# A change to a kernel

A Trainium2 kernel in raw Bass. Each change is traced through the code before it is run; then its result is given, and at the end why.

## The inputs

From the reference program:

~~~python
kernel_name = 'mk_decoder_preln_d2_seqx_r4_ca5b38'
~~~

The reference program's inputs, by name, type and shape:

~~~text
x: float32 [8, 112, 512]
ctx_2048: float32 [8, 375, 512]
mask_Bx1xSxS_fk0: float32 [8, 1, 112, 112]
mask_BxS2_bk0: bool [8, 375]
L0_attn_Wq: float32 [512, 32, 64]
L0_attn_bq: float32 [32, 64]
L0_attn_Wk: float32 [512, 8, 64]
L0_attn_bk: float32 [8, 64]
L0_attn_Wv: float32 [512, 8, 64]
L0_attn_bv: float32 [8, 64]
L0_attn_Wo: float32 [32, 64, 512]
L0_attn_bo: float32 [512]
L0_attn_sinks: float32 [32]
L0_xattn_Wq: float32 [512, 512]
L0_xattn_Wk: float32 [512, 512]
L0_xattn_Wv: float32 [512, 512]
L0_xattn_Wo: float32 [512, 512]
L0_xattn_gate: float32 [1, 32, 1, 1]
L0_ffn_router_logits: float32 [512, 8]
L0_ffn_gating_einsum: float32 [8, 2, 512, 512]
L0_ffn_linear: float32 [8, 512, 512]
L0_ffn_per_expert_scale: float32 [8]
L0_ffn_router_scale: float32 [512]
L1_attn_Wq: float32 [2048, 512]
L1_attn_Wk_down: float32 [64, 512]
L1_attn_Wk_up: float32 [512, 64]
L1_attn_Wv_down: float32 [96, 512]
L1_attn_Wv_up: float32 [512, 96]
L1_attn_k_anchor: float32 [512]
L1_attn_v_anchor: float32 [512]
L1_attn_Wo: float32 [512, 2048]
L1_ffn_amp_w: float32 [512, 512]
L1_ffn_amp_b: float32 [512]
L1_ffn_ph_w: float32 [512, 512]
L1_ffn_ph_b: float32 [512]
L1_ffn_ent_w: float32 [2, 512, 2048]
L1_ffn_ent_b: float32 [2, 2048]
L1_ffn_ent_pw: float32 [2, 2048, 512]
L1_ffn_ent_pb: float32 [2, 512]
L1_ffn_path_w: float32 [2, 2, 512, 512]
L1_ffn_path_b: float32 [2, 2, 512]
L1_ffn_phase: float32 [2, 2, 512]
L1_ffn_ln3_g: float32 [2, 512]
L1_ffn_ln3_b: float32 [2, 512]
L1_ffn_ln4_g: float32 [2, 512]
L1_ffn_ln4_b: float32 [2, 512]
~~~

## The kernel

This version passes the check below. Parts that the changes do not touch are left out, as marked.

~~~python
from contextlib import ExitStack
import numpy as np
import concourse.bass as bass
from concourse import mybir
F32 = mybir.dt.float32
U8 = mybir.dt.uint8
U32 = mybir.dt.uint32
ALU = mybir.AluOpType
ACT = mybir.ActivationFunctionType
AX = mybir.AxisListType
NBATCH = 8
S = 112
# ... lines 13 to 16 left out
NU = NBATCH // UB
# ... lines 18 to 31 left out
    def up(self, name, key, by=1):
        self.n[name] = self.n.get(name, 0) + by
        assert (name, key) not in self.value, (name, key)
        self.value[name, key] = self.n[name]
        return self.of(name), by
    def landed(self, name, key):
        return self.up(name, key, 16)
    def at(self, name, key):
        return (self.of(name), 0) if self.counting else (self.of(name), self.counted[name, key])
# ... lines 41 to 45 left out
    def wait_ge(self, sem, value):
        if value > self.seen.get(sem.name, 0):
            self.seen[sem.name] = value
            self.e.wait_ge(sem, value)
class Counted:
    def then_inc(self, *a):
        return self
    def wait_ge(self, *a, **k):
        return self
# ... lines 55 to 69 left out
def constants():
    parts = []
    def add(name, a):
        at = sum(p.shape[1] for p in parts)
# ... lines 74 to 88 left out
    c0, s0 = np.cos(ang), np.sin(ang)
    add("q0cos", c0 * f(0.125))
    add("q0sin", s0 * f(0.125))
    add("k0cos", c0)
    add("k0sin", s0)
    inv = f(1.0) / f(10000.0) ** (np.arange(0, 16, 2, dtype=f) / f(16))
    ang = np.outer(t, inv).astype(f).T[p % 8]
    c1, s1 = np.cos(ang), np.sin(ang)
    add("qxcos", c1 * f(0.25))
    add("qxsin", s1 * f(0.25))
    add("kxcos", c1)
    add("kxsin", s1)
# ... lines 101 to 115 left out
    add("first", np.tile(SLOTS * np.arange(8), (128, 1)))
# ... lines 117 to 129 left out
COST = {"turn": 0.45, "kq0": 1.6, "vp0": 1.75, "s0": 1.3, "p0": 0.42, "v0": 0.85, "o0": 0.42, "w0": 6.9,
        "pj": 1.55, "rt": 0.4, "vx": 1.75, "ck": 2.55, "cv": 3.5, "xs": 0.45, "xc": 0.65, "xt": 0.42, "xct": 0.45,
        "xv": 0.25, "xcv": 0.25, "xr": 0.2, "xb": 1.8, "xw": 3.5,
        "td": 1.5, "ku": 0.8, "vp1": 0.9, "s1": 2.6, "p1": 0.42, "v1": 1.0, "o1": 0.42, "w1": 6.9,
# ... lines 134 to 136 left out
def rows(st, bs):
    return [("stats", st, b) for b in bs] + [("scale", st, b) for b in bs] + [("turn", st, b) for b in bs]
def expert_rows(bs):
    out = [("scale", 2, bs[0])]
    for b in bs[1:]:
        out += [("scale", 2, b), ("turn", 2, b - 1)]
    return out + [("turn", 2, bs[-1])]
def project0(u):
    return [("kq0", u, c) for c in range(2)] + [("vp0", u, i) for i in range(UB)] + [("kq0", u, c) for c in range(2, 10)]
def attend0(u):
    out = []
    for n in range(5):
        if n < 4:
            out.append(("s0", u, n))
        if n:
            m = n - 1
            out += [("p0", u, m, 0), ("p0", u, m, 1), ("p0", u, m, 2), ("v0", u, m, 0), ("p0", u, m, 3), ("v0", u, m, 1),
                    ("v0", u, m, 2), ("v0", u, m, 3), ("o0", u, m, 0), ("o0", u, m, 1), ("w0", u, m)]
    return out
def projectx(u):
    out, behind = [], None
    for c in range(4):
        for which in range(2):
            out.append(("pj", u, c, which))
            if behind:
                out.append(("rt", *behind))
            behind = (u, c, which)
    return out + [("rt", *behind)]
def context(b):
    return [("ck", b, c) for c in range(4)] + [("cv", b, t) for t in range(3)]
TASKS = [(b, c, kind) for b in range(NBATCH) for c in range(4) for kind in ("own", 0, 1)]
GAP = {"own": 2.0, 0: 5.5, 1: 5.5}
def shifts(n):
    if n >= len(TASKS):
        return []
    b, c, kind = TASKS[n]
    return [("xm", b, c, k) for k in range(3)] if kind == "own" else [("cm", b, c, kind, r) for r in (0, 2)]
def attendx():
    gaps, lag = [], []
    for n in range(len(TASKS) + 2):
        out, pieces = [], shifts(n)
        if n < len(TASKS) and TASKS[n][2] != "own":
            out, pieces = pieces[:1], pieces[1:]
        if n >= 2:
            b, c, kind = TASKS[n - 2]
            turns = [("xt", b, c, par) for par in range(2)] if kind == "own" else [("xct", b, c, kind, t) for t in range(3)]
            for t in turns:
# ... lines 184 to 197 stand in the diff
                out.append(("stats", 2, b))
    return gaps
def cross():
    out, gaps = [], attendx()
    for b in range(NBATCH):
        fill = context(b + 1) + [("load", "ct", b + 2)] * (b + 2 < NBATCH) + [("vx", b + 1)] if b + 1 < NBATCH else [("load", "we", 0)]
        if b % UB == 0 and b // UB + 1 < NU:
            nxt = rows(1, (b + 2, b + 3)) + projectx(b // UB + 1)
            fill, nxt = fill + nxt[:len(nxt) // 2], nxt[len(nxt) // 2:]
        elif b // UB + 1 < NU:
            fill = fill + nxt
        late = expert_rows(range(6)) if b == NBATCH - 1 else []
        mine = range(12 * b, 12 * b + 12)
        whole = sum(cost(s) for s in fill + late) + sum(cost(s) for n in mine for s in gaps[n])
        unit = whole / sum(GAP[TASKS[n][2]] for n in mine)
        due = 0.0
        for n in mine:
            if n == mine[2]:
                fill += late
            out.append(("xs" if TASKS[n][2] == "own" else "xc", *TASKS[n][:2], *TASKS[n][2:][:TASKS[n][2] != "own"]))
            due += unit * GAP[TASKS[n][2]]
            rest = [(s, 0) for s in gaps[n]]
            due -= sum(cost(s) for s in gaps[n])
            some = []
            while fill and (due > cost(fill[0]) / 2 or n == mine[-1]):
                due -= cost(fill[0])
                some.append(fill.pop(0))
            out += spread(gaps[n], some, cost) if gaps[n] else some
    for g in gaps[len(TASKS):]:
        out += g
    return out
def experts():
    out = [("load", "we", 1), ("load", "we", 2), ("load", "w1s", 0), ("scale", 2, 7), ("turn", 2, 7), ("route",), ("rank",)]
    out += [("put", b) for b in range(NBATCH)] + [("load", "experts", 0)] + [("load", "rows", j) for j in range(3)]
    for j in range(NBLK + 1):
        if j < NBLK:
            out += [("bt", j), ("gu", j), ("load", "gu", j + 3)]
        if j:
            out += [("dn", j - 1), ("load", "dn", j + 2), ("load", "rows", j + 2), ("load", "y", j - 1)]
# ... lines 237 to 242 left out
def project1(u):
    return [("td", u, 0), ("td", u, 1), ("ku", u, 0), ("ku", u, 1)] + [("vp1", u, i) for i in range(UB)] + [
        ("kq1", u, c) for c in range(8)]
def attend1(u):
    out = []
    for n in range(6):
        if n < 4:
            out.append(("s1", u, n))
        if 1 <= n <= 4:
            out += [("p1", u, n - 1, 0), ("p1", u, n - 1, 1)]
# ... lines 253 to 256 left out
def readout():
    out = []
    for b in range(NBATCH + 1):
        if b < NBATCH:
            out += [("stats", 4, b), ("scale", 4, b), ("turn", 4, b), ("r5", b)]
        if b >= 1:
            out += [("t5", b - 1), ("v5", b - 1)]
            if b + 1 < NBATCH:
# ... lines 265 to 278 left out
def build_order():
# ... lines 280 to 286 left out
    out += spread(attend0(NU - 1), rows(1, (0, 1)) + projectx(0) + [("vx", 0)] + [("ck", 0, c) for c in range(4)], cost)
    out += [("load", "mask", 0)] + [("cv", 0, t) for t in range(3)] + [("load", "ct", 1)]
    out += cross() + [("scale", 2, 6), ("turn", 2, 6)]
    out += experts()
    out += [("mix", 0), ("get", 4), ("mix", 1), ("get", 5)] + rows(3, (0, 1)) + [("mix", 2), ("get", 6), ("mix", 3), ("get", 7)] + project1(0)[:6]
    out += spread(project1(0)[6:], [("mix", b) for b in range(4, NBATCH)], lambda s: 1.0)
# ... lines 293 to 301 left out
    out += [("stats", 5, 0), ("scale", 5, 0), ("stats", 5, 1), ("scale", 5, 1), ("turn", 5, 0)]
    for b in range(NBATCH):
        if b + 1 < NBATCH:
            out.append(("turn", 5, b + 1))
        if b + 2 < NBATCH:
# ... lines 307 to 309 left out
    out += [("bound", b) for b in range(4, NBATCH)] + [("bcomb", 0), ("bcomb", 1), ("paths", 0)]
    steps = [(l, part, b) for l in range(2) for part in range(2) for b in range(NBATCH)]
    out.append(("turnh", 0, *steps[0]))
    for n, s in enumerate(steps):
# ... lines 314 to 317 left out
        if n + 1 < len(steps):
            out.append(("turnh", n + 1, *steps[n + 1]))
# ... lines 320 to 327 left out
def psum_use(step, late):
    k, a = step[0], step[1:]
    if k == "turn":
        at = {0: ALL if a[1] < 2 else ANY, 1: ANY if a[1] < 2 else LOW, 2: LOW, 3: ALL if a[1] < 2 else ANY, 4: (5, 6, 7),
              5: (4 + a[1] % 2,)}[a[0]]
# ... lines 333 to 337 left out
    if k == "s0":
        return (0, 1, 2, 3), 4, [("sub", a)] * 4
    if k == "s1":
        z = 2 * (a[1] % 2)
        return (z, z + 1), 2, [("causal", a)] * 2
    if k in ("p0", "o0", "p1", "o1"):
# ... lines 344 to 348 left out
    if k == "td":
        return ANY, 1, [("td", a)]
    anyx = LOW if late else ANY
    if k == "pj":
        return anyx, 1, [("pj", a)]
    if k == "rt":
        return anyx, 1, [("rsin", a)]
    if k == "vx":
        return anyx, 1, [("vx", a)]
    if k in ("ck", "cv"):
        return anyx, 1, [(("even_out", "odd_out")[a[1] % 2], step)]
    if k == "xs":
        return (0, 1, 2, 3), 4, [("masked", a)] * 4
    if k == "xc":
        return (0, 1, 2, 3), 4, [("cexp", (*a, r)) for r in range(4)]
    if k in ("xt", "xct"):
        return LOW, 1, [(("even_out", "odd_out")[turned_by(step)], step)]
    if k == "xr":
        return LOW, 1, [("rT", a)]
    if k == "xb":
        return LOW, 2, [("onorm", (*a, n)) for n in range(2)]
    if k == "xw":
        return LOW, 1, [("x", step)]
    if k == "route":
# ... lines 373 to 377 left out
    if k == "gu":
        return ALL, 2, [("gelu", a), ("gate", a)]
    if k == "dn":
# ... lines 381 to 394 left out
    if k == "turnh":
# ... lines 396 to 399 left out
def turned_by(step):
    k, b, c, par = step[:4]
    return (par if k == "xt" else 1 + par * 3 + step[4]) % 2
# ... lines 403 to 406 left out
    for n, step in enumerate(order):
# ... lines 408 to 422 left out
def program(nc, a, out):
    with ExitStack() as ctx:
# ... lines 425 to 427 left out
        up, at, landed = sems.up, sems.at, sems.landed
# ... lines 429 to 431 left out
        x = sb("x", [128, NBATCH, D])
        xT = sb("xT", [128, 4, NBATCH * S])
# ... lines 434 to 438 left out
        st = sb("st", [128, NBATCH, 6])
        mv = sb("mv", [128, NBATCH, 2])
        rstd = sb("rstd", [128, NBATCH])
        veps = sb("veps", [128, NBATCH])
# ... lines 443 to 509 left out
        MK = carve(NBATCH * S).rearrange("p (b n) -> p b n", b=NBATCH)
        SX = carve(2 * 896).rearrange("p (z n) -> p z n", z=2)
# ... lines 512 to 524 left out
        XN2 = carve(NBATCH * D).rearrange("p (b n) -> p b n", b=NBATCH)
# ... lines 526 to 570 left out
        H = carve(NBATCH * D).rearrange("p (b n) -> p b n", b=NBATCH)
# ... lines 572 to 588 left out
        for n, step in enumerate([s for s in order if s[0] == "scale" and s[1] != 2]):
# ... lines 590 to 594 left out
        def x_ready(st_, b):
# ... lines 596 to 598 left out
            return {1: lambda: at("x", ("w0", u, 2 * i + 1)), 2: lambda: at("x", ("xw", b)),
# ... lines 600 to 616 left out
        pts = [s for s in order if s[0] == "p0"]
        pt_slot = {s: n % 3 for n, s in enumerate(pts)}
        lps = [s for s in order if s[0] == "p1"]
        lp_slot = {s: n % 4 for n, s in enumerate(lps)}
        pxs = [s for s in order if s[0] in ("xt", "xct")]
        px_of = {s: PX[n % 4] for n, s in enumerate(pxs)}
        rts = [s[1:] for s in order if s[0] == "pj"]
# ... lines 624 to 627 left out
        def tensor(e, w):
# ... lines 629 to 632 left out
            def turn(st_, b):
                m = bank(("turn", st_, b))
# ... lines 635 to 640 left out
            def turnh(n, l, part, b):
                m = bank(("turnh", n, l, part, b))
# ... lines 643 to 667 left out
            def s0(u, n):
                bank(("s0", u, n))
# ... lines 670 to 678 left out
                o.then_inc(*up("scores", ("s0", u, n)))
            def p0(u, n, q):
                m = bank(("p0", u, n, q))
                w.wait_ge(*at("exp", ("s0", u, n)))
# ... lines 683 to 685 left out
                t.then_inc(*up("p_turned", ("p0", u, n, q)))
            def v0(u, n, q):
                m = bank(("v0", u, n, q))
                i, g, z = n // 2, n % 2, u % 2
                w.wait_ge(*out_of(("p0", u, n, q), q))
                w.wait_ge(*at("vproj", ("vp0", u, i)))
                w.wait_ge(*at("ones", "v0"))
                slot = pt_slot["p0", u, n, q]
# ... lines 694 to 697 left out
            def o0(u, n, h):
                m = bank(("o0", u, n, h))
# ... lines 700 to 703 left out
                t.then_inc(*up("o_turned", ("o0", u, n, h)))
            def w0(u, n):
                m, g = bank(("w0", u, n)), n % 2
                w.wait_ge(*at("d_w0o", 0))
                for h in range(2):
                    w.wait_ge(*out_of(("o0", u, n, h), h))
# ... lines 710 to 712 left out
            def pj(u, c, which):
                m = bank(("pj", u, c, which))
# ... lines 715 to 719 left out
                o.then_inc(*up("proj", ("pj", u, c, which)))
            def rot(u, c, which):
                m = bank(("rt", u, c, which))
                w.wait_ge(*at("pj", (u, c, which)))
                e.matmul(PS[:, m, 0:UT], C("rot"), RT[:, rt_slot[u, c, which], 0, :], start=True, stop=True).then_inc(
                    *up("proj", ("rt", u, c, which)))
            def vx(b):
                m = bank(("vx", b))
# ... lines 728 to 731 left out
                o.then_inc(*up("proj", ("vx", b)))
            def ck(b, c):
                m = bank(("ck", b, c))
# ... lines 735 to 739 left out
                o.then_inc(*up("context", ("ck", b, c)))
            def cv(b, t):
                m = bank(("cv", b, t))
# ... lines 743 to 747 left out
                o.then_inc(*up("context", ("cv", b, t)))
            def xs(b, c):
                bank(("xs", b, c))
                z, i = (b // UB) % 2, b % UB
                w.wait_ge(*at("qm", (b // UB, c)))
                w.wait_ge(*at("ropex", (b // UB, c, 1)))
                for par in range(2):
                    for r in range(4):
                        ro = slice(32 * r, 32 * r + 32)
                        o = e.matmul(PS[0:S, r, bcol(par)], QM[z][ro, c, par, bcol(i)], KX[z][ro, c, bcol(i)], start=True,
                                     stop=True)
                o.then_inc(*up("scores", ("xs", b, c)))
            def xc(b, c, par):
                bank(("xc", b, c, par))
                z, i = (b // UB) % 2, b % UB
                w.wait_ge(*at("qm", (b // UB, c)))
                w.wait_ge(*out_of(("ck", b, c), c))
                for r in range(4):
                    ro = slice(32 * r, 32 * r + 32)
                    o = e.matmul(PS[0:S, r, 0:SC], QM[z][ro, c, par, bcol(i)], KcT[b % 2][ro, c, :], start=True, stop=True)
                    if r % 2:
                        o.then_inc(*up("scores", ("xc", b, c, par, r)))
            def xt(b, c, par):
                m = bank(("xt", b, c, par))
                w.wait_ge(*at("sexp", (b, c)))
                for r in range(4):
                    f = (2 * r + par) * S
                    t = e.transpose(PS[0:S, m, bcol(r)], SX[0:S, c % 2, f:f + S], ident[0:S, 0:S])
                t.then_inc(*up("p_turned", ("xt", b, c, par)))
            def xct(b, c, par, t_):
                m = bank(("xct", b, c, par, t_))
# ... lines 779 to 781 left out
                t.then_inc(*up("p_turned", ("xct", b, c, par, t_)))
            def xv(b, c, par):
                if par == 0 and (b or c):
                    w.wait_ge(*at("ou", (b, c - 1) if c else (b - 1, 3)))
                w.wait_ge(*at("vx", (b,)))
                w.wait_ge(*out_of(("xt", b, c, par), turned_by(("xt", b, c, par))))
                for r in range(4):
                    h = (8 * c + 2 * r + par) * 32
                    o = e.matmul(PS[32 * r:32 * r + 32, 7, bcol(2 * (c % 2))], VX[b % 2][0:S, h:h + 32],
                                 px_of["xt", b, c, par][0:S, bcol(r)], start=par == 0, stop=par == 1)
                o.then_inc(*up("values", ("xv", b, c, par)))
            def xcv(b, c, par, t_):
                s = ("xct", b, c, par, t_)
                w.wait_ge(*out_of(s, turned_by(s)))
                w.wait_ge(*out_of(("cv", b, t_), t_))
# ... lines 797 to 801 left out
            def xr(b):
                m = bank(("xr", b))
                w.wait_ge(*at("recip", b))
                for n in range(2):
                    t = e.transpose(PS[0:32, m, bcol(n)], sums[0:S, b % 2, 32 * n:32 * n + 32], ident[0:S, 0:S])
                t.then_inc(*up("o_turned", ("xr", b)))
            def xb(b):
                bank(("xb", b))
                w.wait_ge(*at("rT", (b,)))
                for n, m in enumerate(bank_of["xb", b]):
# ... lines 812 to 815 left out
            def xw(b):
                m = bank(("xw", b))
# ... lines 818 to 821 left out
                o.then_inc(*up("attended", ("xw", b)))
            def route():
                m = bank(("route",))
                w.wait_ge(*at("wr2", 3))
                for b in range(NBATCH):
# ... lines 827 to 847 left out
            def gu(j):
                bank(("gu", j))
                w.wait_ge(*at("bT", (j,)))
                w.wait_ge(*at(f"d_gu{j % 3}", j))
                for m, off in zip(bank_of["gu", j], (0, 512)):
# ... lines 853 to 857 left out
            def dn(j):
                m = bank(("dn", j))
# ... lines 860 to 865 left out
            def td(u, n):
                m = bank(("td", u, n))
# ... lines 868 to 871 left out
                o.then_inc(*up("proj", ("td", u, n)))
            def ku(u, c):
                m = bank(("ku", u, c))
                w.wait_ge(*at("td", (u, 0)))
# ... lines 876 to 879 left out
            def vp1(u, i):
                m = bank(("vp1", u, i))
                w.wait_ge(*at("td", (u, 1)))
# ... lines 883 to 892 left out
            def s1(u, n):
                m = bank(("s1", u, n))
# ... lines 895 to 903 left out
                o.then_inc(*up("scores", ("s1", u, n)))
            def p1(u, n, r):
                m = bank(("p1", u, n, r))
                w.wait_ge(*at("exp", ("s1", u, n)))
# ... lines 908 to 910 left out
                t.then_inc(*up("p_turned", ("p1", u, n, r)))
            def v1(u, n, r):
                m = bank(("v1", u, n, r))
                i, g, z = n // 2, n % 2, u % 2
                w.wait_ge(*out_of(("p1", u, n, r), r))
                w.wait_ge(*at("vproj", ("vp1", u, i)))
                kv = 2 * g + r
                for j in range(4):
                    o = e.matmul(PS[0:S, m, j * 128:(j + 1) * 128], LP[0:S, lp_slot["p1", u, n, r], bcol(j)],
# ... lines 920 to 988 left out
            do = {"turn": turn, "turnh": turnh, "kq0": kq0, "vp0": vp0, "s0": s0, "p0": p0, "v0": v0, "o0": o0, "w0": w0,
                  "pj": pj, "rt": rot, "vx": vx, "ck": ck, "cv": cv, "xs": xs, "xc": xc, "xt": xt, "xct": xct, "xv": xv,
                  "xcv": xcv, "xr": xr, "xb": xb, "xw": xw, "route": route, "rank": rank, "bt": bt, "gu": gu, "dn": dn, "td": td, "ku": ku, "vp1": vp1,
                  "kq1": kq1, "s1": s1, "p1": p1, "v1": v1, "o1": o1, "w1": w1, "r5": r5, "t5": t5, "v5": v5, "ent": ent,
                  "eb": eb, "amp": amp, "prod": prod}
            for step in order:
                if step[0] in do:
                    do[step[0]](*step[1:])
        def vector(e, w):
# ... lines 998 to 1036 left out
            def s0(u, n):
# ... lines 1038 to 1041 left out
                w.wait_ge(*at("scores", ("s0", u, n)))
# ... lines 1043 to 1050 left out
            def p0(u, n, q):
                if q % 2:
                    w.wait_ge(*at("p_turned", ("p0", u, n, q)))
                    e.tensor_copy(PT[0:S, pt_slot["p0", u, n, q], :], PS[0:S, bank_of["p0", u, n, q][0], 0:448]).then_inc(
                        *up("odd_out", ("p0", u, n, q)))
# ... lines 1056 to 1067 left out
            def o0(u, n, h):
                if h % 2:
                    w.wait_ge(*at("o_turned", ("o0", u, n, h)))
                    e.tensor_copy(OT[:, 4 * h:4 * h + 4, :], by4(PS[:, bank_of["o0", u, n, h][0], 0:448])).then_inc(
                        *up("odd_out", ("o0", u, n, h)))
# ... lines 1073 to 1086 left out
            def ck(b, c):
                if c % 2:
                    w.wait_ge(*at("context", ("ck", b, c)))
                    e.tensor_copy(KcT[b % 2][:, c, :], PS[:, bank_of["ck", b, c][0], 0:SC]).then_inc(
                        *up("odd_out", ("ck", b, c)))
            def cv(b, t):
                if t % 2:
                    w.wait_ge(*at("context", ("cv", b, t)))
                    w.wait_ge(*at("zeros", f"c{b % 2}"))
                    e.tensor_copy(pairs(Vc[b % 2][0:KC, t, :]), by_pair(PS[0:KC, bank_of["cv", b, t][0], :])).then_inc(
                        *up("odd_out", ("cv", b, t)))
            def xm(b, c, piece):
                v3 = SX[0:S, c % 2, :].rearrange("p (h n) -> p h n", h=8)
                sm = sx[0:S, c % 2]
                if piece == 0:
                    w.wait_ge(*at("scores", ("xs", b, c)))
                    w.wait_ge(*at("d_mask", 0))
                    e.tensor_tensor(SX[0:S, c % 2, :].rearrange("p (r a n) -> p r a n", r=4, a=2),
                                    PS[0:S, 0:4, 0:2 * S].rearrange("p r (a n) -> p r a n", a=2),
                                    MK[0:S, b, :].unsqueeze(1).unsqueeze(1).to_broadcast([S, 4, 2, S]), ALU.add).then_inc(
                        *up("masked", (b, c)))
                elif piece == 1:
                    w.wait_ge(*at("masked", (b, c)))
                    e.tensor_reduce(sm[:, 0, :], v3, AX.X, ALU.max).then_inc(*up("own_max", (b, c)))
                elif piece == 3:
                    w.wait_ge(*at("sexp", (b, c)))
                    e.tensor_reduce(sums[0:S, b % 2, 8 * c:8 * c + 8], v3, AX.X, ALU.add).then_inc(*up("own_sum", (b, c)))
                else:
                    w.wait_ge(*at("own_max", (b, c)))
                    e.tensor_scalar(sm[:, 1, :], sm[:, 0, :], FMIN, None, ALU.max).then_inc(*own())
                    settled()
                    e.scalar_tensor_tensor(v3, v3, FMIN, sm[:, 1, :].unsqueeze(2).to_broadcast([S, 8, S]), ALU.max,
                                           ALU.subtract).then_inc(*up("shifted", (b, c)))
            def cm(b, c, par, r):
                m = (b * 4 + c) * 2 + par
                if m >= 2:
                    w.wait_ge(*at("cexp", (*ctx_task[m - 2], 3)))
                w.wait_ge(*at("scores", ("xc", b, c, par, r + 1)))
                e.tensor_reduce(nmx[0:S, par, r:r + 2], PS[0:S, r:r + 2, 0:SC], AX.X, ALU.max, negate=True).then_inc(
                    *up("cmax", (b, c, par, r)))
            def xt(b, c, par):
                s = ("xt", b, c, par)
                if turned_by(s):
                    w.wait_ge(*at("p_turned", s))
                    e.tensor_copy(px_of[s][0:S, :], PS[0:S, bank_of[s][0], 0:448]).then_inc(*up("odd_out", s))
            def xct(b, c, par, t_):
                s = ("xct", b, c, par, t_)
# ... lines 1134 to 1140 stand in the diff
                sm = sums[0:S, b % 2, :]
                e.reciprocal(sm, sm).then_inc(*own())
                settled()
                e.tensor_tensor(sm[:, 32:64], sm[:, 32:64], tg[0:S, :], ALU.mult).then_inc(*up("recip", b))
            def xb(b):
                m = bank_of["xb", b]
                w.wait_ge(*at("ou", (b, 3)))
                w.wait_ge(*at("widened", (b, 0)))
                e.tensor_tensor(OXT[:, :, :], OU[:, :, 0, :], by4(PS[:, m[0], 0:448]), ALU.mult).then_inc(*up("onorm", (b, 0)))
                w.wait_ge(*at("widened", (b, 1)))
                e.tensor_tensor(OU[:, :, 1, :], OU[:, :, 1, :], by4(PS[:, m[1], 0:448]), ALU.mult).then_inc(
                    *up("onorm", (b, 1)))
                w.wait_ge(*at("onorm", (b, 1)))
                e.tensor_tensor(OXT[:, :, :], OXT[:, :, :], OU[:, :, 1, :], ALU.add).then_inc(*up("oxt", b))
            def xw(b):
                add(("xw", b), b, at("x", ("w0", b // UB, 2 * (b % UB) + 1)))
            def route():
                def r8(n):
                    return rsl(rt, n)
                def b8(ap):
                    return ap.unsqueeze(2).to_broadcast([S, 8, 8])
                m = bank_of["route",][0]
                s8 = rt[0:S, 8, :]
                w.wait_ge(*at("sq", (2, 7)))
                e.tensor_scalar(s8[:, 0:8], ss8[0:S, :], 1.0 / D, 1e-6, ALU.mult, ALU.add).then_inc(*up("var", 0))
                w.wait_ge(*at("rms", 0))
                e.tensor_scalar(s8[:, 8:16], s8[:, 8:16], float(np.float32(D) ** -0.5), None, ALU.mult).then_inc(*own())
                settled()
                w.wait_ge(*at("routed", 0))
                e.tensor_tensor(r8(0), PS[0:S, m, 0:64].rearrange("p (b n) -> p b n", b=8), b8(s8[:, 8:16]),
# ... lines 1171 to 1192 left out
            def rank():
# ... lines 1194 to 1220 left out
                e.tensor_tensor(both, C("first"), base, ALU.subtract).then_inc(*own())
# ... lines 1222 to 1279 left out
            def gu(j):
# ... lines 1281 to 1284 left out
                e.tensor_tensor(GA[:, j % 2, :, :], by4(GS), by4(PS[:, bank_of["gu", j][1], :]), ALU.mult).then_inc(
# ... lines 1286 to 1298 left out
            def s1(u, n):
                m, zz = bank_of["s1", u, n][0], n % 2
                sm = ls[0:S, n % 3]
                v3 = LS[0:S, zz, :].rearrange("p (h n) -> p h n", h=8)
                w.wait_ge(*at("scores", ("s1", u, n)))
# ... lines 1304 to 1311 left out
            def p1(u, n, r):
                sm = ls[0:S, n % 3]
                if r == 0:
                    w.wait_ge(*at("exp", ("s1", u, n)))
                    e.reciprocal(sm[:, 2, :], sm[:, 2, :]).then_inc(*up("recip1", (u, n)))
                else:
                    w.wait_ge(*at("p_turned", ("p1", u, n, r)))
                    e.tensor_copy(LP[0:S, lp_slot["p1", u, n, r], :], PS[0:S, bank_of["p1", u, n, r][0], 0:448]).then_inc(
                        *up("odd_out", ("p1", u, n, r)))
# ... lines 1321 to 1397 left out
            def wave(b):
                s_, c_ = wave_room(b)
                wave_end(H[0:S, b, :], s_, c_, ("w", b)).then_inc(*up("cos_sin", b))
            def paths(l):
                p0_, p1_ = (W[:, n + l, :].rearrange("p (k n) -> p k n", k=4) for n in (1, 5))
                m0, m1 = (rb(f"ph{l}{n}", 128).unsqueeze(1).to_broadcast([128, 4, D]) for n in range(2))
                w.wait_ge(*at("mode", 3))
                w.wait_ge(*at(f"d_path{l + 1}", 0))
                e.tensor_tensor(p0_, p0_, m0, ALU.mult).then_inc(*own())
                e.tensor_tensor(p1_, p1_, m1, ALU.mult).then_inc(*own())
                settled()
                e.tensor_tensor(p0_, p0_, p1_, ALU.add).then_inc(*up("paths", l))
            def prod(n, l, part, b):
                y = TS[0:S, n % 4, :]
                w.wait_ge(*at("mixed", n))
                w.wait_ge(*at("biased", n))
                e.tensor_tensor(y, PS[0:S, bank_of["prod", n, l, part, b][0], :], y, ALU.add).then_inc(*up("y", (n,)))
                w.wait_ge(*at("y", (n,)))
                e.bn_stats(st[0:S, b, :], y).then_inc(*own())
                settled()
                e.bn_aggr(mv[0:S, b, :], st[0:S, b, :]).then_inc(*own())
                settled()
                e.tensor_scalar(veps[0:S, b:b + 1], mv[0:S, b, 1:2], 1e-5, None, ALU.add).then_inc(*up("veps", ("h", n)))
            def fin(n, l, part, b):
                y = TS[0:S, n % 4, :]
                w.wait_ge(*at("rstd", ("h", n)))
                e.tensor_scalar(y, y, mv[0:S, b, 0:1], rstd[0:S, b:b + 1], ALU.subtract, ALU.mult).then_inc(*own())
                settled()
                w.wait_ge(*at("d_rows2b", 0))
                e.tensor_tensor(y, y, rb(f"g{3 + part}{l}"), ALU.mult).then_inc(*up("gained", n))
                if (l, part) == (1, 1):
# ... lines 1429 to 1435 stand in the diff
            wr()
            for step in order:
                if step[0] in ("kq0", "ku", "kq1"):
                    rope_in(*step)
                elif step[0] in do:
                    do[step[0]](*step[1:])
        def scalar(e, w):
            def turn(st_, b):
                w.wait_ge(*at("turned", (st_, b)))
                e.activation(xT[:, :, bcol(b)], by4(PS[:, bank_of["turn", st_, b][0], 0:4 * S]), ACT.Copy).then_inc(
                    *up("xT", (st_, b)))
                if st_ == 2:
                    if b:
                        w.wait_ge(*at("sq", (2, b - 1)))
                    e.activation(xn[0:S, 0, :], XN2[0:S, b, :], ACT.Square, accum_out=ss8[0:S, b:b + 1]).then_inc(
                        *up("sq", (2, b)))
            def turnh(n, l, part, b):
                w.wait_ge(*at("turned", ("h", n)))
                e.activation(xT[:, :, bcol(b)], by4(PS[:, bank_of["turnh", n, l, part, b][0], 0:4 * S]), ACT.Copy).then_inc(
                    *up("xT", ("h", n)))
            def s0(u, n):
                z = n % 2
                w.wait_ge(*at("sub", (u, n)))
                e.activation(SS[0:S, z, :], SS[0:S, z, :], ACT.Exp).then_inc(*up("exp", ("s0", u, n)))
                w.wait_ge(*at("sink", (u, n)))
                e.activation(small[0:S, z, 3, 0:16], small[0:S, z, 2, 0:16], ACT.Exp).then_inc(*up("sink_exp", (u, n)))
            def p0(u, n, q):
                if q % 2 == 0:
                    w.wait_ge(*at("p_turned", ("p0", u, n, q)))
                    e.activation(PT[0:S, pt_slot["p0", u, n, q], :], PS[0:S, bank_of["p0", u, n, q][0], 0:448],
                                 ACT.Copy).then_inc(*up("even_out", ("p0", u, n, q)))
            def o0(u, n, h):
                if h == 0:
                    w.wait_ge(*at("o_turned", ("o0", u, n, h)))
                    e.activation(OT[:, 0:4, :], by4(PS[:, bank_of["o0", u, n, h][0], 0:448]), ACT.Copy).then_inc(
                        *up("even_out", ("o0", u, n, h)))
            def pj(u, c, which):
                w.wait_ge(*at("proj", ("pj", u, c, which)))
                w.wait_ge(*at("rope", ("kq0", NU - 1, 9)))
                if (u, c, which) in rt_past:
                    w.wait_ge(*at("ropex", rt_past[u, c, which]))
                e.activation(RT[:, rt_slot[u, c, which], 0, :], PS[:, bank_of["pj", u, c, which][0], 0:UT], ACT.Copy).then_inc(
                    *up("pj", (u, c, which)))
            def vx(b):
                w.wait_ge(*at("proj", ("vx", b)))
                w.wait_ge(*at("zeros", f"x{b % 2}"))
                e.activation(pairs(VX[b % 2][0:S, :]), by_pair(PS[0:S, bank_of["vx", b][0], :]), ACT.Copy).then_inc(
                    *up("vx", (b,)))
            def ck(b, c):
                if c % 2 == 0:
                    w.wait_ge(*at("context", ("ck", b, c)))
                    e.activation(KcT[b % 2][:, c, :], PS[:, bank_of["ck", b, c][0], 0:SC], ACT.Copy).then_inc(
                        *up("even_out", ("ck", b, c)))
            def cv(b, t):
                if t % 2 == 0:
                    w.wait_ge(*at("context", ("cv", b, t)))
                    w.wait_ge(*at("zeros", f"c{b % 2}"))
                    e.activation(pairs(Vc[b % 2][0:KC, t, :]), by_pair(PS[0:KC, bank_of["cv", b, t][0], :]),
                                 ACT.Copy).then_inc(*up("even_out", ("cv", b, t)))
            def xs(b, c):
                w.wait_ge(*at("shifted", (b, c)))
                e.activation(SX[0:S, c % 2, :], SX[0:S, c % 2, :], ACT.Exp).then_inc(*up("sexp", (b, c)))
            def xc(b, c, par):
                if b >= 2:
                    w.wait_ge(*at("onorm", (b - 2, 1)))
                for r in range(4):
                    n = 32 + 8 * c + 2 * r + par
                    w.wait_ge(*at("cmax", (b, c, par, r - r % 2)))
                    e.activation(p_of(b, c, par)[0:S, r, :], PS[0:S, r, 0:SC], ACT.Exp, bias=nmx[0:S, par, r:r + 1],
                                 accum_out=sums[0:S, b % 2, n:n + 1]).then_inc(*up("cexp", (b, c, par, r)))
            def xt(b, c, par):
                s = ("xt", b, c, par)
                if not turned_by(s):
                    w.wait_ge(*at("p_turned", s))
                    e.activation(px_of[s][0:S, :], PS[0:S, bank_of[s][0], 0:448], ACT.Copy).then_inc(*up("even_out", s))
            def xct(b, c, par, t_):
                s = ("xct", b, c, par, t_)
                if not turned_by(s):
                    w.wait_ge(*at("p_turned", s))
                    e.activation(px_of[s][0:KC, :], PS[0:KC, bank_of[s][0], 0:448], ACT.Copy).then_inc(*up("even_out", s))
            def xu(b, c):
                w.wait_ge(*at("values", ("xcv", b, c, 1, 2)))
                if b:
                    w.wait_ge(*at("oxt", b - 1))
                e.activation(OU[:, c, :, :], PS[:, 7, 2 * S * (c % 2):2 * S * (c % 2) + 2 * S].rearrange("p (a n) -> p a n", a=2),
                             ACT.Copy).then_inc(*up("ou", (b, c)))
            def xr(b):
                w.wait_ge(*at("o_turned", ("xr", b)))
                e.activation(rT[:, :, :], PS[0:32, bank_of["xr", b][0], 0:2 * S].rearrange("p (a n) -> p a n", a=2),
                             ACT.Copy).then_inc(*up("rT", (b,)))
            def gate():
                w.wait_ge(*at("d_cst", 0))
                e.activation(tg[:, :], RW("gate", 128), ACT.Tanh).then_inc(*up("tg", 0))
            def route():
                w.wait_ge(*at("r_shift", 0))
                e.activation(rt[0:S, 6, :], rt[0:S, 6, :], ACT.Exp).then_inc(*up("r_exp", 0))
            def gu(j):
                w.wait_ge(*at("gated", j))
                if j:
                    w.wait_ge(*at("gate", (j - 1,)))
                e.activation(GS, PS[:, bank_of["gu", j][0], :], ACT.Gelu_apprx_tanh).then_inc(*up("gelu", (j,)))
            def dn(j):
# ... lines 1538 to 1540 left out
                e.activation(Y[:, j % 2, :], PS[:, bank_of["dn", j][0], :], ACT.Copy).then_inc(*up("y_out", (j,)))
            def td(u, n):
                m = (64, 96)[n]
                w.wait_ge(*at("proj", ("td", u, n)))
                e.activation(LT[0:m, n, :], PS[0:m, bank_of["td", u, n][0], 0:UT], ACT.Copy).then_inc(*up("td", (u, n)))
            def s1(u, n):
# ... lines 1547 to 1549 left out
                for h in range(8):
                    o = e.activation(v3[:, h, :], v3[:, h, :], ACT.Exp, bias=sm[:, 1, h:h + 1], scale=scale1,
                                     accum_out=sm[:, 2, h:h + 1])
                o.then_inc(*up("exp", ("s1", u, n)))
            def p1(u, n, r):
                if r == 0:
                    w.wait_ge(*at("x", ("mix", NBATCH - 1)))
                    w.wait_ge(*at("p_turned", ("p1", u, n, r)))
                    e.activation(LP[0:S, lp_slot["p1", u, n, r], :], PS[0:S, bank_of["p1", u, n, r][0], 0:448],
                                 ACT.Copy).then_inc(*up("even_out", ("p1", u, n, r)))
# ... lines 1560 to 1564 left out
            def r5(b):
                w.wait_ge(*at("shift5", b))
                e.activation(S5[0:S, b % 2, :], S5[0:S, b % 2, :], ACT.Exp, bias=s5[0:S, b, 1:2], scale=scale5,
                             accum_out=s5[0:S, b, 2:3]).then_inc(*up("exp5", b))
            def t5(b):
                w.wait_ge(*at("p_turned", ("t5", b)))
                e.activation(P5[0:KC, b % 2, :, :].rearrange("p t n -> p (t n)"), PS[0:KC, bank_of["t5", b][0], 0:3 * S],
                             ACT.Copy).then_inc(*up("p5", (b,)))
            def wc(l):
                w.wait_ge(*at("product", (l, 15)))
                for m in (0, 2):
                    e.activation(W[:, 8 + l, m * 512:(m + 1) * 512], PS[:, m, :], ACT.Copy).then_inc(
                        *up("even_out", ("wc", l, m)))
                e.activation(BC[0:S, l, :], PS[0:S, 4, :], ACT.Copy).then_inc(*up("bc", (l,)))
            def sines(v, s_, c_, scale, event):
                e.activation(s_, v, ACT.Sin, scale=scale / 2)
                e.activation(c_, v, ACT.Abs).then_inc(*up("abs", event))
                w.wait_ge(*at("abs", event))
                e.activation(c_, c_, ACT.Sin, bias=C("halfpi", 0, v.shape[0]), scale=-scale / 2).then_inc(*up("sines", event))
            def mode(n):
                w.wait_ge(*at("angle", ("m", n)))
                sines(RA[:, 2 + n, :], T5[:, 0, :], T5[:, 1, :], 1.0, ("m", n))
            def bound(b):
                w.wait_ge(*at("amp_in", (b,)))
                e.activation(amp_at(b), amp_at(b), ACT.Sigmoid).then_inc(*up("sigmoid", b))
                w.wait_ge(*at("ph_in", (b,)))
                e.activation(H[0:S, b, :], H[0:S, b, :], ACT.Tanh).then_inc(*up("tanh", b))
            def wave(b):
                s_, c_ = wave_room(b)
                w.wait_ge(*at("tanh", b))
                if b >= 2:
                    w.wait_ge(*at("cos_sin", b - 2))
                if b == 4:
                    w.wait_ge(*at("amped", (7, 1)))
                sines(H[0:S, b, :], s_, c_, float(np.pi), ("w", b))
            do = {"turn": turn, "turnh": turnh, "s0": s0, "p0": p0, "o0": o0, "pj": pj, "vx": vx, "ck": ck, "cv": cv, "xs": xs,
                  "xc": xc, "xt": xt, "xct": xct, "xu": xu, "xr": xr, "route": route, "gu": gu, "dn": dn, "td": td, "s1": s1, "p1": p1,
                  "o1": o1, "r5": r5, "t5": t5, "wc": wc, "mode": mode, "bound": bound, "wave": wave}
            gate()
            for step in order:
                if step[0] in do:
                    do[step[0]](*step[1:])
        def gpsimd(e, w):
            def power(key, b):
                w.wait_ge(*at("veps", key))
                w.wait_ge(*at("mhalf", 0))
                e.tensor_tensor(rstd[0:S, b:b + 1], veps[0:S, b:b + 1], mhalf[0:S, 0:1], ALU.pow).then_inc(*up("rstd", key))
            def scale(st_, b):
                if st_ == 0:
                    w.wait_ge(*at("xn", (0, b)))
                    w.wait_ge(*at("d_cst", 0))
                    e.tensor_tensor(x[0:S, b, :], x[0:S, b, :], RW("bo"), ALU.add).then_inc(*up("bo", b))
            def rope(k, u, c):
                dst, _, _, _, T4 = rope_of((k, u, c))
                w.wait_ge(*at("rope_half", (k, u, c)))
                e.tensor_tensor(dst[:, 0, :], T4[:, 0, :], T4[:, 1, :], ALU.subtract)
                w.wait_ge(*at("rope_in", (k, u, c)))
                e.tensor_tensor(dst[:, 1, :], T4[:, 2, :], T4[:, 3, :], ALU.add).then_inc(*up("rope", (k, u, c)))
            def rot(u, c, which):
                r = rt_slot[u, c, which]
                w.wait_ge(*at("pj", (u, c, which)))
                e.tensor_tensor(two(RT[:, r, 1, :]), two(RT[:, r, 0, :]), over(C(("qxcos", "kxcos")[which]), UB),
                                ALU.mult).then_inc(*up("rcos", (u, c, which)))
                w.wait_ge(*at("rsin", (u, c, which)))
                w.wait_ge(*at("rcos", (u, c, which)))
                if which:
                    e.tensor_tensor(KX[u % 2][:, c, :], RT[:, r, 1, :], RT[:, r, 2, :], ALU.add).then_inc(
                        *up("ropex", (u, c, which)))
                    return
                e.tensor_tensor(RT[:, r, 1, :], RT[:, r, 1, :], RT[:, r, 2, :], ALU.add).then_inc(*up("ropex", (u, c, which)))
                w.wait_ge(*at("ropex", (u, c, which)))
# ... lines 1636 to 1646 left out
            def route():
# ... lines 1648 to 1682 left out
            def turnh(n, l, part, b):
# ... lines 1684 to 1699 left out
            do = {"scale": scale, "rt": rot, "route": route, "put": put, "get": get, "bcomb": bcomb, "wave": wave, "paths": paths,
                  "turnh": turnh, "fin": fin}
            for step in order:
# ... lines 1703 to 1712 left out
                elif step[0] in do:
                    do[step[0]](*step[1:])
        def sync(e, w):
# ... lines 1716 to 1719 left out
            def expert_load(what, j, source):
                g = GROUPS[j % 3]
                if what == "gu":
# ... lines 1723 to 1725 left out
            def load(what, *k):
# ... lines 1727 to 1740 left out
                elif what == "ct":
                    w.wait_ge(*at("context", ("cv", n - 1, 2)) if n else at("proj", ("kq0", NU - 1, 9)))
# ... lines 1743 to 1748 left out
                elif what == "we":
                    w.wait_ge(*(at("attended", ("xw", 7)) if n else at("context", ("cv", 7, 2))))
                    if n == 0:
                        w.wait_ge(*at("proj", ("vx", 7)))
                    expert_load("gu", n, a["we"][n])
                    expert_load("dn", n, a["we"][n])
# ... lines 1755 to 1761 left out
                elif what in ("gu", "dn"):
                    if n < NBLK:
                        w.wait_ge(*at("upped" if what == "gu" else "expert", n - 3))
                        expert_load(what, n, a["we"][n if n < FIRST else 0 if sems.counting else chosen[n - FIRST]])
                elif what == "rows":
                    if n < NBLK:
                        w.wait_ge(*at("d_put", (NBATCH - 1, 1)))
# ... lines 1769 to 1777 left out
                elif what == "w1s":
                    w.wait_ge(*at("attended", ("xw", 7)))
# ... lines 1780 to 1807 left out
                elif what == "rows2b":
                    w.wait_ge(*at("x", ("v5", NBATCH - 1)))
# ... lines 1810 to 1893 left out
def kernel(**inputs):
# ... lines 1895 to 1900 left out
    out = nc.dram_tensor("out", (S, NBATCH, D), F32, kind="ExternalOutput").ap()
# ... lines 1902 to 1904 left out
~~~

## The check

Each version is built for the chip and then run in the instruction-level simulator with its race detector on. The run must end, and the outputs must be finite and agree with the reference within bounds. A version can fail by a data race, a semaphore race, a deadlock, NaN or inf, wrong values, a read of memory that it has not written, or a refusal by the build. The simulator fills memory that was never written with NaN and refuses most reads of bytes that still belong to an earlier tile.

## Change 1, to the kernel above

~~~diff
--- before.py
+++ after.py
@@ -184,14 +184,14 @@
                 out += [t] + pieces[:1]
                 pieces = pieces[1:]
                 lag.append(("xv" if t[0] == "xt" else "xcv", *t[1:]))
-                if len(lag) > 2:
+                if len(lag) > 3:
                     out.append(lag.pop(0))
                     if out[-1][0] == "xcv" and out[-1][3:] == (1, 2):
                         out.append(("xu", *out[-1][1:3]))
         gaps.append(out + pieces + [("xm", *TASKS[n - 2][:2], 3)] * (n >= 2 and TASKS[n - 2][2] == "own"))
-    gaps[-1] += [lag.pop(0), lag.pop(0), ("xu", NBATCH - 1, 3)]
+    gaps[-1] += lag + [("xu", NBATCH - 1, 3)]
     for b in range(NBATCH):
-        for k, step in ((3, ("xr", b)), (4, ("xb", b)), (5, ("xw", b))):
+        for k, step in ((1, ("xd", b)), (3, ("xr", b)), (4, ("xb", b)), (5, ("xw", b))):
             out = gaps[min(12 * (b + 1) + k, len(gaps) - 1)]
             out.append(step)
             if step[0] == "xw":
@@ -1134,7 +1134,7 @@
                 if turned_by(s):
                     w.wait_ge(*at("p_turned", s))
                     e.tensor_copy(px_of[s][0:KC, :], PS[0:KC, bank_of[s][0], 0:448]).then_inc(*up("odd_out", s))
-            def xr(b):
+            def xd(b):
                 w.wait_ge(*at("own_sum", (b, 3)))
                 w.wait_ge(*at("cexp", (b, 3, 1, 3)))
                 w.wait_ge(*at("tg", 0))
@@ -1429,7 +1429,7 @@
                     w.wait_ge(*at("h", n))
                     e.tensor_tensor(x[0:S, b, :], x[0:S, b, :], H[0:S, b, :], ALU.add).then_inc(*up("x", ("fin", b)))
             do = {"stats": stats, "scale": scale, "vp0": vp0, "s0": s0, "p0": p0, "v0": v0, "o0": o0, "w0": w0, "rt": rot,
-                  "ck": ck, "cv": cv, "xm": xm, "cm": cm, "xt": xt, "xct": xct, "xr": xr, "xb": xb, "xw": xw,
+                  "ck": ck, "cv": cv, "xm": xm, "cm": cm, "xt": xt, "xct": xct, "xd": xd, "xb": xb, "xw": xw,
                   "route": route, "rank": rank, "bt": bt, "gu": gu, "mix": mix, "vp1": vp1, "s1": s1, "p1": p1, "v1": v1, "o1": o1, "w1": w1,
                   "mu": mask5, "mode": mode, "r5": r5, "t5": t5, "v5": v5, "wc": wc, "amp": amp, "wave": wave,
                   "paths": paths, "prod": prod, "fin": fin}
~~~

### Trace

1. The hunks, in order.
   - `attendx`: the lag threshold goes from `> 2` to `> 3`. It delays `xv`/`xcv`, so it touches PX slots (`n % 4`), bank 7, `xu`, `VX`, `Vc`.
   - The flush becomes `lag + [("xu", NBATCH - 1, 3)]`.
   - A new step `("xd", b)` goes in gap 12(b+1)+1.
   - The vector function `xr` is renamed `xd` (in-place reciprocal of `sums`, event `recip`).
   - The vector `do` table has `xd` in place of `xr`.

2. Lag by hand. Number the turns n. After turn 3 is appended the list holds 0..3, so value step 0 pops. In general value n-3 pops after turn n, where formerly it was n-2. FIFO order is kept.

3. Are four PX slots still enough? Turn n's copy writes slot `n % 4`, last read by value n-4. That value popped after turn n-1, so it precedes turn n in the order. The copy waits on `p_turned` of turn n, attached to a TensorE instruction behind value n-4. The Trainium skill's TensorE page says MATMULs start and complete in program order, so the read is finished. For n=4: value 0 reads PX[0], turn 4 follows, and only then is PX[0] copied. The margin is exactly zero spare slots, yet ordered. Value n-4 also waited `out_of` for the old copy, so a slot changing copy engine is ordered too.

4. Flush. At the end `lag` holds three items, `xcv` (7,3,1,0), (7,3,1,1), (7,3,1,2). All are emitted, then `xu(7,3)`. The in-loop test `out[-1][3:] == (1, 2)` has not fired for that one, so `xu(7,3)` occurs once.

5. Does `xb(b)` still follow `xu(b,3)`? Task 12b+11 turns in gap 12b+13, leaving three items. Gap 12b+14 is own: two turns, two pops. Gap 12b+15 pops (1,2) after its first turn and emits `xu(b,3)`. `xb` is at the end of gap 12b+16. PE's bank 7 wait, `ou` of the previous c, names an `xu` emitted before the next `xv`. No cycle arises.

6. `xu(b,0)` waits `oxt` of b-1. Its last value (task 12b+2, turned in gap 12b+4) pops in gap 12b+6, while `xb(b-1)` stands in gap 12b+4. That closes. Both halves of bank 7 still go through the `ou` chain, and the FIFO order on TensorE keeps a `start` from clearing a group still open.

7. Is `Vc` overwritten before a delayed `xcv` reads it? `cv(b+1,t)` writes `Vc[(b+1) % 2]`, which batch b-1 reads. Its copy waits only `context` and `zeros`, so protection is PE order. The last `xcv(b-1,3,1,2)` is now in gap 12b+3. Fill for b=6: printed costs give about 22.5 of fill and 27.7 in gaps over GAP 52, unit about 0.97. By n=12b+2 only ck 0, 1, 2 are out. For b=1, 3, 5, which take the larger share of `projectx`, unit about 1.16: ck 0..3 are out by 12b+2; `due` is about -0.7 at 12b+3 and 1.8 at 12b+4, just over the 1.75 that cv needs; cv0 comes in gap 12b+4. Some costs are left out, but the distance is more than a gap. `vx(b+1)` comes after the cv steps, and `xv(b-1,3,1)` pops earlier still.

8. SX and context-probability buffers: they are read by `xt`/`xct`, whose positions do not move. `xs(b,c+2)` remains behind `xt(b,c)` on PE.

9. `xd` earlier: are `sums` complete? It waits `own_sum (b,3)` (gap 12b+11), `cexp (b,3,1,3)` (needs `cm` in gap 12b+11) and `tg`. All producers precede gap 12b+13 in the order, so vector cannot block on its own later step. Earlier c values are covered by queue order and monotone counts.

10. Who supplies `recip`? Vector `xd` at gap +1; PE `xr` at gap +3 waits it. For b=7, 12·8+1=97 is the last of 98 gaps, so xd, xr, xb, xw are appended in that order after the flush. The next writers of `sums[b % 2]` belong to batch b+2: `xm` piece 3 comes later on vector, and `xc` still waits `onorm (b-2,1)`.

11. Dispatch. `xd` is absent from PE and scalar tables and skipped by `if step[0] in do`. Scalar and PE keep `xr`. Whether `cost` and `psum_use` give a default for an unnamed step is in left-out lines. `xd` has no printed entry, and neither do `xm`, `cm` and `xu`, which reach both from the gaps.

12. Weighing: no operand changes, only order. The riskiest access is the PX copy of turn n over value n-4's operand, closed by `p_turned` behind that matmul on TensorE's in-order queue. Next is `Vc` against the fill, closed by pacing. The forecast is a pass, with remaining doubt in the left-out cost and bank tables.

Verdict before the run: it passes the check (chance of passing: 86 in 100).

### Result

The version deadlocked.

~~~text
DeadlockException: Deadlock detected!
simulate(): machine quiescent with 58 timeline(s) still parked — deadlock:
  core 0 I-10853: parked on SemWait { wait: SyncWait { sync_type: semaphore, id: 162, ant_name: Some("p_turned"), wait_mode: sem_ge_imm, wait_value: Some(77), wait_reg: None }, receive_overhead_ns: 7 }
  core 0 I-14033: parked on SemWait { wait: SyncWait { sync_type: semaphore, id: 216, ant_name: Some("shifted"), wait_mode: sem_ge_imm, wait_value: Some(3), wait_reg: None }, receive_overhead_ns: 8 }
[cut]
~~~

## Trying a fix

With `UB` likely 2, 64 `p0` turns precede, so `p_turned` 77 is `xct(0,1,0,2)`, copied by vector; `shifted` 3 is (0,2), awaited by scalar `xs(0,2)`. The tensor engine's line is cut. Threshold `> 3` moves `xcv(0,0,1,2)` and `xu(0,0)` into gap 6, behind `xs(0,2)` on scalar. There `xv(0,1,0)` precedes turn `xct(0,1,0,2)` and waits `ou` (0,0). Scalar cannot reach `xu` before `shifted`; vector has `xm(0,2,2)` behind that turn's copy; the turn is behind `xv`. The ring closes, against step 5. The repair must put the third `xm` piece ahead of that `xv`, in every own gap. Doing so where `pieces` are dealt out keeps the lag of three and the bank 7 wait.

~~~diff
--- before.py
+++ after.py
@@ -182,6 +182,7 @@
             turns = [("xt", b, c, par) for par in range(2)] if kind == "own" else [("xct", b, c, kind, t) for t in range(3)]
             for t in turns:
-                out += [t] + pieces[:1]
-                pieces = pieces[1:]
+                take = 2 if len(pieces) == 2 else 1
+                out += [t] + pieces[:take]
+                pieces = pieces[take:]
                 lag.append(("xv" if t[0] == "xt" else "xcv", *t[1:]))
                 if len(lag) > 3:
~~~

An own gap now deals `xm` 0 after its first turn and 1 and 2 after its second, before `xv` and the third turn. Vector can signal `shifted` without the third turn, so scalar reaches `xu` and releases `xv`. Context gaps never hold two pieces, so they keep their order. `xm` 2 still waits `own_max`, and no count changes. The remaining risk is the fill that `spread` interleaves and a race that the deadlock hid, in `Vc` above all. Chance of passing: 87 in 100.

The patched version passed the check.

The run confirms that dealing the third `xm` piece before the popped `xv` ends the deadlock, and it showed no race in `Vc`; the patched version was not run on a chip. The patch cures the fault and keeps the lag of three. It gives up one interleaving: vector now takes the third turn's copy after `xm` piece 2 instead of before it. The unit size stayed a marked guess at left-out lines, and the tensor engine's place at `xv(0,1,0)` is read from the order, since its line is cut. The word "must" in the try is too strict: giving the third turn's copy to scalar, where it comes behind `xu`, would open this ring too (not run), and gap 3 needed no repair, as `xv(0,0,0)` there waits for no `ou`.

## Why change 1 failed

The rule comes from the code: each engine takes its steps in list order, so a signal placed behind a wait on its own queue cannot be sent before that wait is met. At the old lag, `xu(b,c)` stood one gap earlier, ahead of the `xs` that now blocks it. A chip would hang too (not run): the Trainium skill's hang page lists unsatisfiable semaphore waits as a cause.

The trace in hindsight. Step 5 went wrong. It placed `xu(b,3)` correctly, in gap 12b+15 after the first turn, then ended "PE's bank 7 wait, `ou` of the previous c, names an `xu` emitted before the next `xv`. No cycle arises." It assumed that an earlier place in the list is enough. It checked `xu` against `xv` only, not against what scalar must finish before reaching `xu`. Its words "Gap 12b+14 is own" hold only for the task turned there; the gap itself follows a context task. Step 6 put `xu(b,0)` in gap 12b+6, which for b=0 is the gap that deadlocked, but tested it against `oxt` only.

The missing check was on a wait that names a later step. Scalar's `xs` opens with `at("shifted", (b, c))`, yet the `xm` piece that signals it comes after `xs` in the list. List order alone therefore cannot rule out a ring across that stretch. The patched version shortens the stretch so that the popped `xv` falls outside it.

Step 12's forecast of a pass was false too: it left doubt only in the left-out cost and bank tables, though the waits that close the ring are printed.

To carry over. When a change moves a signal or a wait in an engine's queue, as the longer lag moved `xu` behind `xs` here, walk each engine's queue through that stretch and look for a wait ahead of the signal that depends, through other engines, on the signal itself.
